# A change to a kernel

A Trainium2 kernel in raw Bass. Each change is traced through the code before it is run; then its result is given, and at the end why.

## The inputs

From the reference program:

~~~python
kernel_name = 'mk_adj_resnorm_d1_adj_256_c655f7'
_drawn_inputs = setup_inputs
def setup_inputs(seed: int = 0):
    np.random.seed(seed)
    _w = jnp.asarray
    def _rec_inputs():
        import jax
        import jax.numpy as jnp
        _gk = jax.random.key(seed)
        x = -0.0005207 + 1.001 * jax.random.normal(jax.random.fold_in(_gk, 1), (8, 2048, 256), jnp.float32)
        _a = jax.random.bernoulli(jax.random.fold_in(_gk, 2), 0.015625, (8, 2048, 2048))
        _a = jnp.logical_or(_a, jnp.swapaxes(_a, -1, -2))
        _a = jnp.logical_or(_a, jnp.eye(2048, dtype=bool))
        adj = _a.astype(jnp.int32)
        return x, adj
    x, adj = _rec_inputs()
    def _L0_gnn_setup():
        import jax, jax.numpy as jnp
        import numpy as np
        NEG_INF = -1000000000.0
        LRELU_ALPHA = 0.2
        key = jax.random.key(seed)
        k1, k2, k3, k4, k5 = jax.random.split(key, 5)
        B, N, Din, H, F = (8, 1024, 256, 4, 64)
        X = jax.random.normal(k1, (B, N, Din), dtype=jnp.float32)
        A = jax.random.randint(k2, (B, N, N), 0, 2).astype(jnp.int32)
        W = jax.random.normal(k3, (Din, H * F), dtype=jnp.float32) * np.sqrt(2.0 / (Din + H * F))
        a_src = jax.random.normal(k4, (H, F), dtype=jnp.float32) * np.sqrt(2.0 / (1 + F))
        a_dst = jax.random.normal(k5, (H, F), dtype=jnp.float32) * np.sqrt(2.0 / (1 + F))
        return {'X': X, 'A': A, 'W': W, 'a_src': a_src, 'a_dst': a_dst}
    _L0_gnn_all = _L0_gnn_setup()
    _L0_gnn_in = {k: v for k, v in _L0_gnn_all.items() if k in ('W', 'a_src', 'a_dst', )}
    del _L0_gnn_all
    return {
        "x": x,
        "adj": adj,
        "L0_gnn_W": _L0_gnn_in["W"],
        "L0_gnn_a_src": _L0_gnn_in["a_src"],
        "L0_gnn_a_dst": _L0_gnn_in["a_dst"],
    }
def setup_inputs(seed=0):
    import zlib
    import numpy as np
    out = dict(_drawn_inputs(seed))
    spreads = {}
    factors = {}
    for name, (base, spread) in spreads.items():
        noise = np.random.default_rng([zlib.crc32(name.encode()), seed]).standard_normal(out[name].shape)
        drawn = base * np.exp(spread * noise) if base else spread * noise
        out[name] = jnp.asarray(drawn.astype(out[name].dtype))
    for name, factor in factors.items():
        out[name] = (out[name] * factor).astype(out[name].dtype)
    return out
~~~

## The kernel

This version passes the check below. Parts that the changes do not touch are left out, as marked.

~~~python
import numpy as np
import concourse.bass as bass
from concourse import mybir
from contextlib import ExitStack
F32, F16, BF16 = mybir.dt.float32, mybir.dt.float16, mybir.dt.bfloat16
F8, I32, U8 = mybir.dt.float8e4, mybir.dt.int32, mybir.dt.uint8
ALU, ACT, AX = mybir.AluOpType, mybir.ActivationFunctionType, mybir.AxisListType
ON_SCALAR = (4, 3, 3, 3)
def gat_resnorm(nc, x, adj, w, a_src, a_dst, out):
    B, N, D = x.shape
    H, F = a_src.shape
    P = 128
    NK = N // (2 * P)
    NJ = 2 * NK
    HALF = N // 2
    NI = HALF // P
    C = F + 1
    UB = 2 * H
    NCH = NK // 2
    NP = NI // 2
    DC = D // P
    WC = D + 2 * H
    SLOPE = 0.2
    ONE = 8
    BIG = float(2.0 ** 100)
    VSCALE = float(2.0 ** 14)
    TINY = float(2.0 ** -80)
    ONES = ONE * 0x01010101
    x_pairs = x.rearrange("b (k p e) d -> b k p e d", p=P, e=2)
    out_pairs = out.rearrange("b (k p e) d -> b k p e d", p=P, e=2)
    adj_tiles = adj.rearrange("b (t p) j -> (b t) p j", p=P)
    s_rows = nc.dram_tensor("s_rows", (B, H, N), F32).ap()
    ctx = ExitStack()
    with ctx:
        def sb(name, shape, dt):
            return ctx.enter_context(nc.sbuf_tensor(name, shape, dt))
        def pb(name, shape, dt):
            return ctx.enter_context(nc.psum_tensor(name, shape, dt))
        def sem(name):
            return ctx.enter_context(nc.semaphore(name))
        pos = sb("pos", [P, 2, NK, 2 * HALF], U8)
        neg = sb("neg", [P, 2, NK, 2 * HALF], U8)
        sign = sb("sign", [P, 2, 2, 2 * HALF], U8)
        adjT = sb("adjT", [P, 2, NK, 2 * HALF], U8)
        adj_in = sb("adj_in", [P, 2, N], BF16)
        adj_code = sb("adj_code", [P, 2, N], U8)
        values = sb("values", [P, H, NJ, 2, 2 * C], F16)
        wh = sb("wh", [P, NJ, H, C], F32)
        sd = sb("sd", [P, 2 * H, NK, 2], F32)
        s_bc = sb("s_bc", [P, 2, HALF], F32)
        x_in = sb("x_in", [P, 2, 2, D], F32)
# ... lines 52 to 57 left out
        resid = sb("resid", [P, 2, 2, D], F32)
        expo = sb("expo", [P, 2, D], F32)
        scaled = sb("scaled", [P, NK, C], F32)
        wh_sum = sb("wh_sum", [P, 2, H, F], F32)
# ... lines 62 to 79 left out
        stats = small[:, 30:42].rearrange("p (t n) -> p t n", t=2)
        moments = small[:, 42:46].rearrange("p (t n) -> p t n", t=2)
        var_eps, rstd, minus_half = small[:, 46:48], small[:, 48:50], small[:, 50:52]
        sT = wh_sum[0:H * NK, 0, :, :].rearrange("p h f -> p (h f)").rearrange("p (n e) -> p n e", e=2)
        a_bc = values[:, 0, :, :, :].rearrange("p a b c -> p (a b c)").bitcast(F32)[:, 0:2 * H * F]
        a_prod = values[:, 1, :, :, :].rearrange("p a b c -> p (a b c)").bitcast(F32)[:, 0:H * F]
        acc = pb("acc", [P, 4, 512], F32)
# ... lines 87 to 95 left out
        resid_loaded = [sem(f"resid_loaded{i}") for i in range(2)]
        adj_loaded = [sem(f"adj_loaded{i}") for i in range(2)]
        s_stored = sem("s_stored")
# ... lines 99 to 101 left out
        adj_coded = sem("adj_coded")
        adj_turned = sem("adj_turned")
        adj_kept = sem("adj_kept")
        x_turned = sem("x_turned")
        x_kept = sem("x_kept")
        wh_made = sem("wh_made")
        wh_kept = sem("wh_kept")
# ... lines 109 to 115 left out
        sums_made = sem("sums_made")
        sums_kept = sem("sums_kept")
        sums_read = sem("sums_read")
        part_steps = sem("part_steps")
        recip_made = sem("recip_made")
        heads_made = sem("heads_made")
        value_steps = sem("value_steps")
        values_made = sem("values_made")
        tops_made = sem("tops_made")
        tops_shared = sem("tops_shared")
# ... lines 126 to 128 left out
        mean_made = sem("mean_made")
        fold_made = sem("fold_made")
        latched = sem("latched")
        wtop_latched = sem("wtop_latched")
        resid_less = sem("resid_less")
        elu_exp = sem("elu_exp")
        norm_steps = sem("norm_steps")
        rstd_made = sem("rstd_made")
        out_made = sem("out_made")
        NCONST = 9
        LEAD = 2
        NF = 9
        NS = 7
        NADD = NJ // 2 - 1
        def wait(eng, s, value):
            if not isinstance(value, int) or value > 0:
                eng.wait_ge(s, value)
        def apart(eng):
            eng.sem_inc(waits_passed, 1)
        def batches(eng, body):
            body(0, True, False)
            with eng.Fori(1, B - 1) as b:
                body(b, False, False)
            body(B - 1, False, True)
        X_SLOTS = range(3, 6)
        X_STEPS = len(X_SLOTS) * NI
        def x_step(q):
            return q * (X_STEPS - 4) // (NK - 1)
        def x_pairs_at(k, t, later):
            return [q for q in range(NK) if k in X_SLOTS and x_step(q) + later == NI * (k - X_SLOTS[0]) + t]
        block = ctx.enter_context(nc.Block())
        @block.sync
        def _(sp):
            def load_x(b, q):
                wait(sp, x_turned, NK * b + q - 1)
                apart(sp)
                sp.dma_start(x_in[:, q % 2, :, :], x_pairs[b, q, :, :, :]).then_inc(x_loaded[q % 2], 16)
            def load_s(b, k):
                u = UB * b + k
                if k == 0:
                    wait(sp, s_stored, 16 * (b + 1))
                    apart(sp)
                wait(sp, scalar_signs, NCH * (u - 1))
                apart(sp)
                wait(sp, vector_signs, (4 * NCH - sum(ON_SCALAR)) * (u - 1))
                apart(sp)
                half, h = k // H, k % H
                sp.dma_start(s_bc[:, k % 2, :],
                             s_rows[b, h:h + 1, half * HALF:(half + 1) * HALF].to_broadcast([P, HALF])
                             ).then_inc(s_loaded[k % 2], 16)
            def store_s(b):
                wait(sp, s_kept, b + 1)
                apart(sp)
                sp.dma_start(s_rows[b, :, :].rearrange("h (k n) -> (h k) n", k=NK),
                             wh_sum[0:H * NK, 0, :, :].rearrange("p h f -> p (h f)")).then_inc(s_stored, 16)
            def load_resid(b, k):
                wait(sp, out_stored[k % 2], 8 * (UB * b + k - k % 2))
                apart(sp)
                sp.dma_start(resid[:, k % 2, :, :], x_pairs[b, k, :, :, :]).then_inc(resid_loaded[k % 2], 16)
            def store_out(b, k):
                r = UB * b + k
                wait(sp, out_made, 2 * (r + 1))
                apart(sp)
                sp.dma_start(out_pairs[b, k, :, :, :], resid[:, k % 2, :, :]).then_inc(out_stored[k % 2], 16)
            for c in range(DC):
                sp.dma_start(w_aug[:, c, 0:D], w[c * P:(c + 1) * P, :]).then_inc(w_loaded, 16)
            for i, a in enumerate((a_src, a_dst)):
                sp.dma_start(a_bc[:, i * H * F:(i + 1) * H * F],
                             a.rearrange("(o h) f -> o (h f)", o=1).to_broadcast([P, H * F])
                             ).then_inc(w_loaded, 16)
            for q in range(NK):
                load_x(0, q)
            store_s(0)
            load_s(0, 0)
            load_s(0, 1)
            def slot(b, k, first, last):
                if k < UB - 2:
                    load_s(b, k + 2)
                elif not last:
                    if k == UB - 2:
                        store_s(b + 1)
                    load_s(b + 1, k + 2 - UB)
                if not (first and k < 5):
                    store_out(b if k >= 5 else b - 1, (k - 5) % UB)
                if not (first and k < 3):
                    load_resid(b if k >= 3 else b - 1, (k - 3) % UB)
                if not last:
                    for q in {2: (0, 1), 3: (2, 3, 4), 4: (5, 6, 7)}.get(k, ()):
                        load_x(b + 1, q)
            def body(b, first, last):
                for k in range(UB):
                    slot(b, k, first, last)
# ... lines 221 to 225 left out
            for i in range(2):
                sp.wait_ge(out_stored[i], 16 * UB * B // 2)
        @block.gpsimd
        def _(pool):
            def load_adj(n, i):
                wait(pool, adj_coded, n - 1)
                pool.dma_start(adj_in[:, i, :], adj_tiles[n, :, :]).then_inc(adj_loaded[i], 16)
            def value_step(b, h, i, after):
                g, t0 = i // 2, (i % 2) * NK
                step = 4 * (H * b + h) + i
                if i == 0:
                    wait(pool, factor_steps, NF * (b + 1))
                    if after is not None:
                        wait(pool, sums_made, NP * after)
                hi = values[:, h, t0:t0 + NK, g, 0:C]
                lo = values[:, h, t0:t0 + NK, g, C:2 * C]
                wait(pool, values_made, step)
                pool.tensor_tensor(scaled[:, :, :], wh[:, t0:t0 + NK, h, :],
                                   edge_n[:, g, h, t0:t0 + NK].unsqueeze(2).to_broadcast([P, NK, C]),
                                   ALU.mult).then_inc(value_steps, 1)
                wait(pool, value_steps, 2 * step + 1)
                apart(pool)
                pool.tensor_scalar(hi, scaled[:, :, :], 1.0, 0.0, ALU.mult, ALU.add).then_inc(value_steps, 1)
                wait(pool, value_steps, 2 * step + 2)
                pool.tensor_tensor(lo, scaled[:, :, :], hi, ALU.subtract).then_inc(values_made, 1)
            def share_tops(b):
                wait(pool, tops_made, 2 * (b + 1))
                apart(pool)
                pool.partition_all_reduce(top_all[:, :], top[:, :], P, bass.bass_isa.ReduceOp.max
                                          ).then_inc(tops_shared, 1)
            def add_wh(b):
                wait(pool, wh_kept, 2 * NK * (b + 1))
                wait(pool, s_stored, 16 * (b + 1))
                for i in range(NADD):
                    a = wh[:, 0:2, :, 0:F] if i == 0 else wh_sum[:, :, :, :]
                    wait(pool, wh_added, NADD * b + i)
                    pool.tensor_tensor(wh_sum[:, :, :, :], a, wh[:, 2 * i + 2:2 * i + 4, :, 0:F],
                                       ALU.add).then_inc(wh_added, 1)
            def latch(b):
                wait(pool, heads_made, UB * b)
                wait(pool, exps_made, 4 * (b + 1))
                wait(pool, fold_made, b + 1)
                wait(pool, part_steps, 3 * NP * UB * b)
                apart(pool)
                pool.tensor_scalar(alpha[:, :, :, :], alpha_next[:, :, :, :], 1.0, 0.0, ALU.mult, ALU.add
                                   ).then_inc(latched, 1)
                pool.tensor_scalar(fold[:, :, :], fold_next[:, :, :], 1.0, 0.0, ALU.mult, ALU.add
                                   ).then_inc(latched, 1)
                wait(pool, latched, 2 * (b + 1))
# ... lines 275 to 293 left out
            def finish_heads(b, k):
                half, h = k // H, k % H
                u = UB * b + k
                wait(pool, recip_made, 2 * (u + 1))
                wait(pool, out_made, 2 * (UB * b + half * H - H))
                pool.tensor_tensor(heads[:, half, :, h * F:(h + 1) * F], row[:, :, 0:F],
                                   recip_w[:, :].unsqueeze(2).to_broadcast([P, NI, F]), ALU.mult
                                   ).then_inc(heads_made, 1)
                wait(pool, heads_made, u + 1)
            def less_one(b, k):
                wait(pool, resid_loaded[k % 2], 8 * (UB * b + k - k % 2) + 16)
                apart(pool)
                pool.tensor_scalar(resid[:, k % 2, :, :], resid[:, k % 2, :, :], 1.0, -1.0, ALU.mult, ALU.add
                                   ).then_inc(resid_less, 1)
            def inv_std(b, k):
                r = UB * b + k
                wait(pool, norm_steps, NS * (r + 1))
                pool.tensor_tensor(rstd[:, :], var_eps[:, :], minus_half[:, :], ALU.pow).then_inc(rstd_made, 1)
# ... lines 312 to 319 left out
            for ident in (id32, id16):
                pool.affine_select(out=ident[:, :], in_=ident[:, :], compare_op=ALU.not_equal, fill=1.0, base=0,
                                   pattern=[[-1, P]], channel_multiplier=1).then_inc(consts_made, 1)
            for n in range(NI + 4):
                load_adj(n, n % 2)
            share_tops(0)
            add_wh(0)
            for i in range(4):
                value_step(0, 0, i, None)
            def slot(b, k, first, last):
                if not (first and k == 0):
                    finish_heads(b if k else b - 1, (k - 1) % UB)
                if k == 0:
                    latch(b)
                if not (first and k < 4):
                    less_one(b if k >= 4 else b - 1, (k - 4) % UB)
                for c in range(NP):
                    epilogue(b, k, c)
                    if k < H - 1:
                        value_step(b, k + 1, c, UB * b - H + k + 2)
                    if k == UB - 1 and not last:
                        value_step(b + 1, 0, c, UB * b + H + 1)
                    if c < 2 and (not last or k < H - 2):
                        load_adj(2 * NI * b + 2 * k + NI + 4 + c, c)
                    if c == 1 and k == UB - 2 and not last:
                        share_tops(b + 1)
                        add_wh(b + 1)
                if not (first and k < 4):
                    inv_std(b if k >= 4 else b - 1, (k - 4) % UB)
            def body(b, first, last):
                for k in range(UB):
                    slot(b, k, first, last)
            batches(pool, body)
            finish_heads(B - 1, UB - 1)
            for k in range(4, UB):
                less_one(B - 1, k)
                inv_std(B - 1, k)
        @block.scalar
        def _(act):
            def keep_xT(b, q):
                wait(act, x_turned, NK * b + q + 1)
                wait(act, wh_made, NK * b + q)
                act.activation(xT[:, :, :, :], xT_ps, ACT.Copy).then_inc(x_kept, 1)
            def keep_wh(b, q):
                wait(act, wh_made, NK * b + q + 1)
                if q == 0:
                    wait(act, values_made, 4 * H * b)
                    wait(act, wh_added, NADD * b)
                    wait(act, factor_steps, NF * b)
                    wait(act, d_flipped, b)
                    wait(act, s_turned, b)
                act.activation(wh[:, 2 * q:2 * q + 2, :, 0:F],
                               wh_ps[:, :, 0:D].rearrange("p e (h f) -> p e h f", h=H), ACT.Copy
                               ).then_inc(wh_kept, 1)
                act.activation(sd[:, :, q, :], wh_ps[:, :, D:WC].rearrange("p e c -> p c e"), ACT.Copy
                               ).then_inc(wh_kept, 1)
            def factor_exps(b):
                def f(n):
                    wait(act, factor_steps, NF * b + n)
                wait(act, latched, 2 * b)
                f(4)
                act.activation(edge[:, 0, :, :], shifted[:, :, :], ACT.Exp).then_inc(exps_made, 1)
                act.activation(edge[:, 1, :, :], shifted[:, :, :], ACT.Exp, scale=SLOPE).then_inc(exps_made, 1)
                f(7)
                act.activation(alpha_next[:, 0, :, :], above[:, 1, :, :], ACT.Exp, scale=1 - SLOPE
                               ).then_inc(exps_made, 1)
                act.activation(alpha_next[:, 1, :, :], above[:, 2, :, :], ACT.Exp, scale=SLOPE - 1
                               ).then_inc(exps_made, 1)
            def make_big(b):
                wait(act, wh_kept, 2 * NK * (b + 1))
                wait(act, scalar_signs, NCH * UB * b)
                act.activation(big_d[:, :, :, :], sd[:, H:2 * H, :, :], ACT.Copy, scale=BIG).then_inc(big_made, 1)
                wait(act, big_made, b + 1)
            def signs(b, k, c):
                h = k % H
                m = NCH * (UB * b + k) + c
                if c == 0:
                    wait(act, s_loaded[k % 2], 8 * (UB * b + k - k % 2) + 16)
                wait(act, masks_made, 2 * (m - 1))
                apart(act)
                for i in range(ON_SCALAR[c]):
                    kk, e = i // 2, i % 2
                    a = act.activation(sign[:, c % 2, kk, e:2 * HALF:2].bitcast(F8), s_bc[:, k % 2, :], ACT.Relu,
                                       bias=big_d[:, h, 2 * c + kk, e:e + 1], scale=BIG, saturate=False)
                a.then_inc(scalar_signs, 1)
            def keep_sums(b, k, c):
                m = NP * (UB * b + k) + c
                bank = (2 * c) % 4
                wait(act, sums_made, m + 1)
                wait(act, sums_read, m - 1)
                act.activation(sums[:, c % 2, :, :, :].rearrange("p t g n -> p t (g n)"),
                               acc[:, bank:bank + 2, 0:4 * C], ACT.Copy).then_inc(sums_kept, 1)
            def elu_part(b, k):
                half, c, r = k // H, k % H, UB * b + k
                wait(act, heads_made, UB * b + (half + 1) * H)
                wait(act, norm_steps, NS * (r - 1) + 2)
                act.activation(expo[:, :, :], heads[:, half, 2 * c:2 * c + 2, :], ACT.Exp).then_inc(elu_exp, 1)
            for q in range(NK):
                keep_xT(0, q)
                keep_wh(0, q)
            make_big(0)
            factor_exps(0)
            for c in range(NCH):
                signs(0, 0, c)
            for c in range(LEAD):
                signs(0, 1, c)
            def slot(b, k, first, last):
                for c in range(NCH):
                    ahead = k + 1 + (c + LEAD) // NCH
                    if ahead == UB and c + LEAD == NCH and not last:
                        make_big(b + 1)
                    if ahead < UB:
                        signs(b, ahead, (c + LEAD) % NCH)
                    elif not last:
                        signs(b + 1, ahead - UB, (c + LEAD) % NCH)
                    if not last:
                        for t in (2 * c, 2 * c + 1):
                            for q in x_pairs_at(k, t, 3):
                                keep_wh(b + 1, q)
                            for q in x_pairs_at(k, t, 1):
                                keep_xT(b + 1, q)
                    keep_sums(b, k, c)
                    if c == 3 and k == UB - 2 and not last:
                        factor_exps(b + 1)
                    if c == 2 and not (first and k < 4):
                        elu_part(b if k >= 4 else b - 1, (k - 4) % UB)
            def body(b, first, last):
                for k in range(UB):
                    slot(b, k, first, last)
            batches(act, body)
            for k in range(4, UB):
                elu_part(B - 1, k)
        @block.vector
        def _(dve):
            def code_adj(n, i):
                wait(dve, adj_loaded[i], 8 * (n - i) + 16)
                wait(dve, adj_turned, n - 1)
                dve.tensor_scalar(adj_code[:, i, :], adj_in[:, i, :], 0.0, float(ONE - 1),
                                  ALU.is_gt, ALU.add).then_inc(adj_coded, 1)
            def keep_adj(n, g, half, t):
                wait(dve, adj_turned, n + 1)
                wait(dve, masks_made, 2 * NCH * H * (g - 1))
                dve.tensor_copy(adjT[:, half, :, 2 * t * P:2 * (t + 1) * P].bitcast(I32),
                                adj_ps[:, :, :].bitcast(I32)).then_inc(adj_kept, 1)
            def keep_s(b):
                wait(dve, s_turned, b + 1)
                wait(dve, mean_made, b)
                dve.tensor_copy(sT.rearrange("p n e -> p e n"), sT_ps).then_inc(s_kept, 1)
            def tops(b):
                wait(dve, wh_kept, 2 * NK * (b + 1))
                wait(dve, tops_shared, b)
                dve.tensor_reduce(top[:, 0:H], sd[:, H:2 * H, :, :], AX.XY, ALU.max).then_inc(tops_made, 1)
                dve.tensor_reduce(top[:, H:H + 1], wh[:, :, :, 0:F], AX.XYZ, ALU.max,
                                  apply_absolute_value=True).then_inc(tops_made, 1)
            def factors(b):
                n = [0]
                def step(ins):
                    n[0] += 1
                    ins.then_inc(factor_steps, 1)
                    wait(dve, factor_steps, NF * b + n[0])
                s = sd[:, 0:H, :, :].rearrange("p h k e -> p h (k e)")
                d = sd[:, H:2 * H, :, :].rearrange("p h k e -> p h (k e)")
                D_bc = top_all[:, 0:H].unsqueeze(2).to_broadcast([P, H, NJ])
                wait(dve, tops_shared, b + 1)
                wait(dve, wtop_latched, b)
                step(dve.tensor_scalar(w_top[:, 0:1], top_all[:, H:H + 1], 1e-30, None, ALU.max))
                step(dve.reciprocal(w_top[:, 1:2], w_top[:, 0:1]))
                step(dve.tensor_scalar(w_top[:, 2:3], w_top[:, 1:2], VSCALE, None, ALU.mult))
                step(dve.tensor_tensor(shifted[:, :, :], d, D_bc, ALU.subtract))
                step(dve.tensor_tensor(above[:, 0, :, :], s, D_bc, ALU.add))
                step(dve.tensor_scalar(above[:, 1, :, :], above[:, 0, :, :], 0.0, None, ALU.min))
                step(dve.tensor_scalar(above[:, 2, :, :], above[:, 0, :, :], 0.0, None, ALU.max))
            def factors_end(b):
                dve.tensor_scalar(wh[:, :, :, F], ones[:, :].rearrange("p (j h) -> p j h", h=H), w_top[:, 0:1], None,
                                  ALU.mult).then_inc(factor_steps, 1)
                wait(dve, exps_made, 4 * b + 2)
                wait(dve, values_made, 4 * H * b)
                dve.tensor_scalar(edge_n[:, :, :, :], edge[:, :, :, :], w_top[:, 2:3], None, ALU.mult
                                  ).then_inc(factor_steps, 1)
            def make_fold(b):
                wait(dve, mean_made, b + 1)
                wait(dve, latched, 2 * b)
                dve.tensor_scalar(fold_next[:, :, 0:F], wh_ps[:, 1, 0:H * F].rearrange("p (h f) -> p h f", h=H),
                                  w_top[:, 1:2], None, ALU.mult).then_inc(fold_made, 1)
            def flip_d(b):
                wait(dve, vector_signs, (4 * NCH - sum(ON_SCALAR)) * UB * b)
                dve.tensor_scalar(neg_d[:, :, :, :], sd[:, H:2 * H, :, :], -1.0, None, ALU.mult
                                  ).then_inc(d_flipped, 1)
                wait(dve, d_flipped, b + 1)
            def signs(b, k, c):
                h = k % H
                m = NCH * (UB * b + k) + c
                if c == 0:
                    wait(dve, s_loaded[k % 2], 8 * (UB * b + k - k % 2) + 16)
                for i in range(ON_SCALAR[c], 4):
                    kk, e = i // 2, i % 2
                    wait(dve, masks_made, 2 * (m - 1))
                    dve.tensor_scalar(sign[:, c % 2, kk, e:2 * HALF:2], s_bc[:, k % 2, :],
                                      neg_d[:, h, 2 * c + kk, e:e + 1], float(ONE), ALU.is_gt, ALU.mult
                                      ).then_inc(vector_signs, 1)
# ... lines 520 to 528 left out
                def words(t):
                    return t.rearrange("p k n -> p (k n)").bitcast(I32)
# ... lines 531 to 548 left out
            def norm_start(b, k):
                half, c, i, r = k // H, k % H, k % 2, UB * b + k
                n = [0]
                def step(ins):
                    n[0] += 1
                    ins.then_inc(norm_steps, 1)
                wait(dve, elu_exp, r + 1)
                wait(dve, resid_less, r + 1)
                res = resid[:, i, :, :]
                step(dve.scalar_tensor_tensor(expo[:, :, :], expo[:, :, :], 1.0, res, ALU.min, ALU.add))
                wait(dve, norm_steps, NS * r + 1)
                step(dve.scalar_tensor_tensor(res, heads[:, half, 2 * c:2 * c + 2, :], 0.0, expo[:, :, :],
                                              ALU.max, ALU.add))
                wait(dve, norm_steps, NS * r + 2)
                for t in range(2):
                    step(dve.bn_stats(stats[:, t, :], resid[:, i, t, :]))
                wait(dve, norm_steps, NS * r + 4)
                apart(dve)
                for t in range(2):
                    step(dve.bn_aggr(moments[:, t, :], stats[:, t, :]))
                wait(dve, norm_steps, NS * r + 6)
                wait(dve, rstd_made, r)
                step(dve.tensor_scalar(var_eps[:, :], moments[:, :, 1], 1e-5, None, ALU.add))
# ... lines 572 to 588 left out
                                      ).then_inc(waug_made, 1)
                    done += 2
            for n in range(NI):
                code_adj(n, n % 2)
                if n:
                    keep_adj(n - 1, 0, 0, n - 1)
            keep_adj(NI - 1, 0, 0, NI - 1)
            for n in range(NI, NI + 2):
                code_adj(n, n % 2)
            for n in range(NI, NI + 2):
                keep_adj(n, 1, 1, n - NI)
                code_adj(n + 2, n % 2)
            keep_s(0)
            tops(0)
            flip_d(0)
# ... lines 604 to 609 left out
            def slot(b, k, first, last):
                more = not (last and k == UB - 1)
                nb, nk = (b, k + 1) if k < UB - 1 else (b + 1, 0)
                turn = not last or k < H - 1
                code = not last or k < H - 2
                n0 = 2 * NI * b + 2 * k + NI + 2
                g = 2 * nb + nk // H + 1
                half, t0 = (nk // H + 1) % 2, 2 * (nk % H)
                if k == UB - 1 and more:
                    flip_d(nb)
                for c in range(NCH):
                    if more:
                        signs(nb, nk, c)
                        masks(nb, nk, c)
                    if c == 0 and not (first and k == 0):
                        make_recip(b if k else b - 1, (k - 1) % UB)
                    if c == 0 and k == 0:
                        latch_top(b)
                    if c == 0 and not (first and k < 5):
                        norm_end(b if k >= 5 else b - 1, (k - 5) % UB)
                    if c == 1 and turn:
                        keep_adj(n0, g, half, t0)
                    if c == 3 and not (first and k < 4):
                        norm_start(b if k >= 4 else b - 1, (k - 4) % UB)
                    if c == 3 and turn:
                        keep_adj(n0 + 1, g, half, t0 + 1)
                    if c in (2, 3) and code:
                        code_adj(n0 + c, c % 2)
                    if k == UB - 2 and not last:
                        if c == 0:
                            keep_s(b + 1)
                            tops(b + 1)
                        if c == 2:
                            factors(b + 1)
                    if k == UB - 1 and not last and c == 0:
                        factors_end(b + 1)
                    if k == UB - 1 and not last and c == 2:
                        make_fold(b + 1)
            def body(b, first, last):
                for k in range(UB):
                    slot(b, k, first, last)
# ... lines 651 to 656 left out
        @block.tensor
        def _(pe):
            def turn_adj(n, i):
                wait(pe, adj_coded, n + 1)
                wait(pe, adj_kept, n)
                for kk in range(NK):
                    t = pe.transpose(adj_ps[:, kk, :],
                                     adj_code[:, i, 2 * P * kk:2 * P * (kk + 1)].bitcast(BF16), id16[:, :])
                t.then_inc(adj_turned, 1)
            def turn_x(b, q):
                wait(pe, x_loaded[q % 2], 16 * (NK // 2 * b + q // 2 + 1))
                wait(pe, x_kept, NK * b + q)
                for e in range(2):
                    for c in range(DC):
                        t = pe.transpose(xT_ps[:, e, c, :], x_in[:, q % 2, e, c * P:(c + 1) * P], id32[:, :])
                t.then_inc(x_turned, 1)
            def project(b, q):
                wait(pe, x_kept, NK * b + q + 1)
                wait(pe, wh_kept, 2 * (NK * b + q))
                if q == 0:
                    wait(pe, fold_made, b)
                for e in range(2):
                    for c in range(DC):
                        t = pe.matmul(wh_ps[:, e, 0:WC], xT[:, e, c, :], w_aug[:, c, :],
                                      start=(c == 0), stop=(c == DC - 1))
                t.then_inc(wh_made, 1)
            def turn_s(b):
                wait(pe, wh_kept, 2 * NK * (b + 1))
                for e in range(2):
                    t = pe.transpose(sT_ps[:, e, :], sd[:, 0:H, :, e].rearrange("p h k -> p (h k)"), id32[:, :])
                t.then_inc(s_turned, 1)
            def mean(b):
                wait(pe, wh_added, NADD * (b + 1))
                for t in range(2):
                    m = pe.matmul(wh_ps[:, 1, 0:H * F], mean_w[:, :], wh_sum[:, t, :, :].rearrange("p h f -> p (h f)"),
                                  start=(t == 0), stop=(t == 1))
                m.then_inc(mean_made, 1)
            def row_tile(b, k, t):
                h = k % H
                m = NP * (UB * b + k) + t // 2
                if t == 0:
                    wait(pe, masks_made, 2 * NCH * (UB * b + k + 1))
                    wait(pe, values_made, 4 * (H * b + h + 1))
                if t % 2 == 0:
                    wait(pe, sums_kept, m - 1)
                    apart(pe)
                for g, mask in enumerate((pos, neg)):
                    rows = mask[:, k % 2, :, :].rearrange("p k (q n r e) -> p k q r e n", n=P, r=2, e=2)
                    for j in range(NJ):
                        i = pe.matmul(acc[:, t % 4, 2 * C * g:2 * C * (g + 1)],
                                      rows[:, j // 2, t // 2, t % 2, j % 2, :].bitcast(F8),
                                      values[:, h, j, g, :], start=(j == 0), stop=(j == NJ - 1))
                if t % 2:
                    i.then_inc(sums_made, 1)
# ... lines 711 to 720 left out
            def slot(b, k, first, last):
                for t in range(NI):
                    if not last:
                        for q in x_pairs_at(k, t, 2):
                            project(b + 1, q)
                        for q in x_pairs_at(k, t, 0):
                            turn_x(b + 1, q)
                    if t == 0 and k == UB - 2 and not last:
                        turn_s(b + 1)
                    if t == 3 and k == UB - 1 and not last:
                        mean(b + 1)
                    row_tile(b, k, t)
                    if t in (2, 5) and (not last or k < H - 1):
                        n = 2 * NI * b + 2 * k + NI + 2 + (t == 5)
                        turn_adj(n, int(t == 5))
            def body(b, first, last):
                for k in range(UB):
                    slot(b, k, first, last)
            batches(pe, body)
_INS = ['x', 'adj', 'L0_gnn_W', 'L0_gnn_a_src', 'L0_gnn_a_dst']
def kernel(**inputs):
# ... lines 742 to 747 left out
    for name in _INS:
        a = _np.ascontiguousarray(inputs[name])
        arrays[f"in_{name}_dram"] = a
        args.append(nc.dram_tensor(f"in_{name}_dram", a.shape, _mybir.dt.from_np(a.dtype), kind="ExternalInput").ap())
    shape = inputs['x'].shape
    args.append(nc.dram_tensor("out_0_dram", shape, _mybir.dt.float32, kind="ExternalOutput").ap())
# ... lines 754 to 757 left out
~~~

## The check

Each version is built for the chip and then run in the instruction-level simulator with its race detector on. The run must end, and the outputs must be finite and agree with the reference within bounds. A version can fail by a data race, a semaphore race, a deadlock, NaN or inf, wrong values, a read of memory that it has not written, or a refusal by the build. The simulator fills memory that was never written with NaN and refuses most reads of bytes that still belong to an earlier tile.

## Change 1, to the kernel above

~~~diff
--- before.py
+++ after.py
@@ -42,7 +42,7 @@
         neg = sb("neg", [P, 2, NK, 2 * HALF], U8)
         sign = sb("sign", [P, 2, 2, 2 * HALF], U8)
         adjT = sb("adjT", [P, 2, NK, 2 * HALF], U8)
-        adj_in = sb("adj_in", [P, 2, N], BF16)
+        adj_in = sb("adj_in", [P, 2, N // 2], I32)
         adj_code = sb("adj_code", [P, 2, N], U8)
         values = sb("values", [P, H, NJ, 2, 2 * C], F16)
         wh = sb("wh", [P, NJ, H, C], F32)
@@ -80,7 +80,7 @@
         stats = small[:, 30:42].rearrange("p (t n) -> p t n", t=2)
         moments = small[:, 42:46].rearrange("p (t n) -> p t n", t=2)
         var_eps, rstd, minus_half = small[:, 46:48], small[:, 48:50], small[:, 50:52]
-        sT = wh_sum[0:H * NK, 0, :, :].rearrange("p h f -> p (h f)").rearrange("p (n e) -> p n e", e=2)
+        sT = x_in[0:H * NK, 0, 0, :].rearrange("p (n e) -> p n e", e=2)
         a_bc = values[:, 0, :, :, :].rearrange("p a b c -> p (a b c)").bitcast(F32)[:, 0:2 * H * F]
         a_prod = values[:, 1, :, :, :].rearrange("p a b c -> p (a b c)").bitcast(F32)[:, 0:H * F]
         acc = pb("acc", [P, 4, 512], F32)
@@ -119,7 +119,8 @@
         part_steps = sem("part_steps")
         recip_made = sem("recip_made")
         heads_made = sem("heads_made")
-        value_steps = sem("value_steps")
+        values_scaled = sem("values_scaled")
+        highs_made = sem("highs_made")
         values_made = sem("values_made")
         tops_made = sem("tops_made")
         tops_shared = sem("tops_shared")
@@ -130,7 +131,6 @@
         fold_made = sem("fold_made")
         latched = sem("latched")
         wtop_latched = sem("wtop_latched")
-        resid_less = sem("resid_less")
         elu_exp = sem("elu_exp")
         norm_steps = sem("norm_steps")
         rstd_made = sem("rstd_made")
@@ -150,17 +150,27 @@
             with eng.Fori(1, B - 1) as b:
                 body(b, False, False)
             body(B - 1, False, True)
-        X_SLOTS = range(3, 6)
-        X_STEPS = len(X_SLOTS) * NI
+        X_START = NI * 2 + NI // 2
+        X_STEPS = 3 * NI
         def x_step(q):
             return q * (X_STEPS - 4) // (NK - 1)
         def x_pairs_at(k, t, later):
-            return [q for q in range(NK) if k in X_SLOTS and x_step(q) + later == NI * (k - X_SLOTS[0]) + t]
+            return [q for q in range(NK) if x_step(q) + later == NI * k + t - X_START]
+        V_START = NCH * (UB - 2) + 2
+        def value_step_at(b, k, c, first, last):
+            if k < H:
+                n = NCH * (UB + k) + c - V_START
+                return None if first or n >= 4 * H else (b, n // 4, n % 4)
+            n = NCH * k + c - V_START
+            return None if last or n < 0 else (b + 1, n // 4, n % 4)
         block = ctx.enter_context(nc.Block())
         @block.sync
         def _(sp):
             def load_x(b, q):
                 wait(sp, x_turned, NK * b + q - 1)
+                apart(sp)
+                if q == 0:
+                    wait(sp, s_stored, 16 * b)
                 apart(sp)
                 sp.dma_start(x_in[:, q % 2, :, :], x_pairs[b, q, :, :, :]).then_inc(x_loaded[q % 2], 16)
             def load_s(b, k):
@@ -180,7 +190,7 @@
                 wait(sp, s_kept, b + 1)
                 apart(sp)
                 sp.dma_start(s_rows[b, :, :].rearrange("h (k n) -> (h k) n", k=NK),
-                             wh_sum[0:H * NK, 0, :, :].rearrange("p h f -> p (h f)")).then_inc(s_stored, 16)
+                             x_in[0:H * NK, 0, 0, :]).then_inc(s_stored, 16)
             def load_resid(b, k):
                 wait(sp, out_stored[k % 2], 8 * (UB * b + k - k % 2))
                 apart(sp)
@@ -196,25 +206,42 @@
                 sp.dma_start(a_bc[:, i * H * F:(i + 1) * H * F],
                              a.rearrange("(o h) f -> o (h f)", o=1).to_broadcast([P, H * F])
                              ).then_inc(w_loaded, 16)
+            def load_adj(n, i):
+                wait(sp, adj_coded, 2 * (n - 1) + i + 1)
+                apart(sp)
+                sp.dma_start(adj_in[:, i, :], adj_tiles[n, :, i * (N // 2):(i + 1) * (N // 2)]
+                             ).then_inc(adj_loaded[i], 16)
             for q in range(NK):
                 load_x(0, q)
+                load_adj(q, 0)
+                load_adj(q, 1)
+            for n in range(NI, NI + 4):
+                load_adj(n, 0)
+                load_adj(n, 1)
             store_s(0)
             load_s(0, 0)
             load_s(0, 1)
+            load_adj(NI + 4, 0)
+            load_adj(NI + 4, 1)
             def slot(b, k, first, last):
                 if k < UB - 2:
                     load_s(b, k + 2)
                 elif not last:
-                    if k == UB - 2:
-                        store_s(b + 1)
                     load_s(b + 1, k + 2 - UB)
                 if not (first and k < 5):
                     store_out(b if k >= 5 else b - 1, (k - 5) % UB)
                 if not (first and k < 3):
                     load_resid(b if k >= 3 else b - 1, (k - 3) % UB)
-                if not last:
-                    for q in {2: (0, 1), 3: (2, 3, 4), 4: (5, 6, 7)}.get(k, ()):
-                        load_x(b + 1, q)
+                for i in range(4):
+                    n = 2 * NI * b + 2 * k + NI + 5 + i // 2
+                    if not last or 2 * NI * (B - 1) + 2 * k + NI + 5 + i // 2 < 2 * NI * B:
+                        load_adj(n, i % 2)
+                    if not last and i % 2:
+                        for q in {(1, 1): (0,), (1, 3): (1,), (2, 3): (2, 3), (3, 1): (4,),
+                                  (3, 3): (5,), (4, 1): (6, 7)}.get((k, i), ()):
+                            load_x(b + 1, q)
+                if k == UB - 3 and not last:
+                    store_s(b + 1)
             def body(b, first, last):
                 for k in range(UB):
                     slot(b, k, first, last)
@@ -227,37 +254,32 @@
                 sp.wait_ge(out_stored[i], 16 * UB * B // 2)
         @block.gpsimd
         def _(pool):
-            def load_adj(n, i):
-                wait(pool, adj_coded, n - 1)
-                pool.dma_start(adj_in[:, i, :], adj_tiles[n, :, :]).then_inc(adj_loaded[i], 16)
-            def value_step(b, h, i, after):
+            def scale_values(b, h, i):
                 g, t0 = i // 2, (i % 2) * NK
                 step = 4 * (H * b + h) + i
                 if i == 0:
                     wait(pool, factor_steps, NF * (b + 1))
-                    if after is not None:
-                        wait(pool, sums_made, NP * after)
-                hi = values[:, h, t0:t0 + NK, g, 0:C]
-                lo = values[:, h, t0:t0 + NK, g, C:2 * C]
                 wait(pool, values_made, step)
                 pool.tensor_tensor(scaled[:, :, :], wh[:, t0:t0 + NK, h, :],
                                    edge_n[:, g, h, t0:t0 + NK].unsqueeze(2).to_broadcast([P, NK, C]),
-                                   ALU.mult).then_inc(value_steps, 1)
-                wait(pool, value_steps, 2 * step + 1)
-                apart(pool)
-                pool.tensor_scalar(hi, scaled[:, :, :], 1.0, 0.0, ALU.mult, ALU.add).then_inc(value_steps, 1)
-                wait(pool, value_steps, 2 * step + 2)
-                pool.tensor_tensor(lo, scaled[:, :, :], hi, ALU.subtract).then_inc(values_made, 1)
+                                   ALU.mult).then_inc(values_scaled, 1)
+            def low_values(b, h, i):
+                g, t0 = i // 2, (i % 2) * NK
+                step = 4 * (H * b + h) + i
+                wait(pool, highs_made, step + 1)
+                pool.tensor_tensor(values[:, h, t0:t0 + NK, g, C:2 * C], scaled[:, :, :],
+                                   values[:, h, t0:t0 + NK, g, 0:C], ALU.subtract).then_inc(values_made, 1)
             def share_tops(b):
                 wait(pool, tops_made, 2 * (b + 1))
                 apart(pool)
                 pool.partition_all_reduce(top_all[:, :], top[:, :], P, bass.bass_isa.ReduceOp.max
                                           ).then_inc(tops_shared, 1)
-            def add_wh(b):
-                wait(pool, wh_kept, 2 * NK * (b + 1))
-                wait(pool, s_stored, 16 * (b + 1))
-                for i in range(NADD):
+            def add_wh(b, adds):
+                for i in adds:
                     a = wh[:, 0:2, :, 0:F] if i == 0 else wh_sum[:, :, :, :]
+                    wait(pool, wh_kept, 2 * (NK * b + i + 2))
+                    if i == 0:
+                        wait(pool, mean_made, b)
                     wait(pool, wh_added, NADD * b + i)
                     pool.tensor_tensor(wh_sum[:, :, :, :], a, wh[:, 2 * i + 2:2 * i + 4, :, 0:F],
                                        ALU.add).then_inc(wh_added, 1)
@@ -300,11 +322,6 @@
                                    recip_w[:, :].unsqueeze(2).to_broadcast([P, NI, F]), ALU.mult
                                    ).then_inc(heads_made, 1)
                 wait(pool, heads_made, u + 1)
-            def less_one(b, k):
-                wait(pool, resid_loaded[k % 2], 8 * (UB * b + k - k % 2) + 16)
-                apart(pool)
-                pool.tensor_scalar(resid[:, k % 2, :, :], resid[:, k % 2, :, :], 1.0, -1.0, ALU.mult, ALU.add
-                                   ).then_inc(resid_less, 1)
             def inv_std(b, k):
                 r = UB * b + k
                 wait(pool, norm_steps, NS * (r + 1))
@@ -320,30 +337,29 @@
             for ident in (id32, id16):
                 pool.affine_select(out=ident[:, :], in_=ident[:, :], compare_op=ALU.not_equal, fill=1.0, base=0,
                                    pattern=[[-1, P]], channel_multiplier=1).then_inc(consts_made, 1)
-            for n in range(NI + 4):
-                load_adj(n, n % 2)
+            add_wh(0, range(NADD))
             share_tops(0)
-            add_wh(0)
-            for i in range(4):
-                value_step(0, 0, i, None)
+            for h in range(H):
+                for i in range(4):
+                    scale_values(0, h, i)
+                    low_values(0, h, i)
             def slot(b, k, first, last):
                 if not (first and k == 0):
                     finish_heads(b if k else b - 1, (k - 1) % UB)
                 if k == 0:
                     latch(b)
-                if not (first and k < 4):
-                    less_one(b if k >= 4 else b - 1, (k - 4) % UB)
                 for c in range(NP):
+                    v = value_step_at(b, k, c, first, last)
+                    if v:
+                        scale_values(*v)
+                    if k == UB - 3 and c == 3 and not last:
+                        share_tops(b + 1)
                     epilogue(b, k, c)
-                    if k < H - 1:
-                        value_step(b, k + 1, c, UB * b - H + k + 2)
-                    if k == UB - 1 and not last:
-                        value_step(b + 1, 0, c, UB * b + H + 1)
-                    if c < 2 and (not last or k < H - 2):
-                        load_adj(2 * NI * b + 2 * k + NI + 4 + c, c)
-                    if c == 1 and k == UB - 2 and not last:
-                        share_tops(b + 1)
-                        add_wh(b + 1)
+                    if v:
+                        low_values(*v)
+                    if not last:
+                        adds = {(4, 0): (0, 1, 2), (5, 0): (3, 4), (5, 3): (5,), (6, 0): (6,)}.get((k, c), ())
+                        add_wh(b + 1, adds)
                 if not (first and k < 4):
                     inv_std(b if k >= 4 else b - 1, (k - 4) % UB)
             def body(b, first, last):
@@ -352,7 +368,6 @@
             batches(pool, body)
             finish_heads(B - 1, UB - 1)
             for k in range(4, UB):
-                less_one(B - 1, k)
                 inv_std(B - 1, k)
         @block.scalar
         def _(act):
@@ -414,13 +429,22 @@
                 wait(act, heads_made, UB * b + (half + 1) * H)
                 wait(act, norm_steps, NS * (r - 1) + 2)
                 act.activation(expo[:, :, :], heads[:, half, 2 * c:2 * c + 2, :], ACT.Exp).then_inc(elu_exp, 1)
+            def high_values(b, h, i):
+                g, t0 = i // 2, (i % 2) * NK
+                step = 4 * (H * b + h) + i
+                wait(act, values_scaled, step + 1)
+                if i == 0:
+                    wait(act, sums_made, NP * (UB * b - H + h + 1))
+                act.activation(values[:, h, t0:t0 + NK, g, 0:C], scaled[:, :, :], ACT.Copy).then_inc(highs_made, 1)
             for q in range(NK):
                 keep_xT(0, q)
                 keep_wh(0, q)
             make_big(0)
             factor_exps(0)
-            for c in range(NCH):
-                signs(0, 0, c)
+            for h in range(H):
+                for i in range(4):
+                    high_values(0, h, i)
+                signs(0, 0, h)
             for c in range(LEAD):
                 signs(0, 1, c)
             def slot(b, k, first, last):
@@ -438,8 +462,11 @@
                                 keep_wh(b + 1, q)
                             for q in x_pairs_at(k, t, 1):
                                 keep_xT(b + 1, q)
+                    v = value_step_at(b, k, c, first, last)
+                    if v:
+                        high_values(*v)
                     keep_sums(b, k, c)
-                    if c == 3 and k == UB - 2 and not last:
+                    if c == 0 and k == UB - 2 and not last:
                         factor_exps(b + 1)
                     if c == 2 and not (first and k < 4):
                         elu_part(b if k >= 4 else b - 1, (k - 4) % UB)
@@ -451,11 +478,12 @@
                 elu_part(B - 1, k)
         @block.vector
         def _(dve):
-            def code_adj(n, i):
-                wait(dve, adj_loaded[i], 8 * (n - i) + 16)
-                wait(dve, adj_turned, n - 1)
-                dve.tensor_scalar(adj_code[:, i, :], adj_in[:, i, :], 0.0, float(ONE - 1),
-                                  ALU.is_gt, ALU.add).then_inc(adj_coded, 1)
+            def code_adj(n, i, half):
+                wait(dve, adj_loaded[half], 16 * (n + 1))
+                if half == 0:
+                    wait(dve, adj_turned, n - 1)
+                dve.tensor_scalar(adj_code[:, i, half * (N // 2):(half + 1) * (N // 2)], adj_in[:, half, :],
+                                  0.0, float(ONE - 1), ALU.is_gt, ALU.add).then_inc(adj_coded, 1)
             def keep_adj(n, g, half, t):
                 wait(dve, adj_turned, n + 1)
                 wait(dve, masks_made, 2 * NCH * H * (g - 1))
@@ -463,7 +491,7 @@
                                 adj_ps[:, :, :].bitcast(I32)).then_inc(adj_kept, 1)
             def keep_s(b):
                 wait(dve, s_turned, b + 1)
-                wait(dve, mean_made, b)
+                wait(dve, x_turned, NK * (b + 1))
                 dve.tensor_copy(sT.rearrange("p n e -> p e n"), sT_ps).then_inc(s_kept, 1)
             def tops(b):
                 wait(dve, wh_kept, 2 * NK * (b + 1))
@@ -553,7 +581,7 @@
                     n[0] += 1
                     ins.then_inc(norm_steps, 1)
                 wait(dve, elu_exp, r + 1)
-                wait(dve, resid_less, r + 1)
+                wait(dve, resid_loaded[i], 8 * (UB * b + k - i) + 16)
                 res = resid[:, i, :, :]
                 step(dve.scalar_tensor_tensor(expo[:, :, :], expo[:, :, :], 1.0, res, ALU.min, ALU.add))
                 wait(dve, norm_steps, NS * r + 1)
@@ -589,15 +617,18 @@
                                       ).then_inc(waug_made, 1)
                     done += 2
             for n in range(NI):
-                code_adj(n, n % 2)
+                code_adj(n, n % 2, 0)
+                code_adj(n, n % 2, 1)
                 if n:
                     keep_adj(n - 1, 0, 0, n - 1)
             keep_adj(NI - 1, 0, 0, NI - 1)
             for n in range(NI, NI + 2):
-                code_adj(n, n % 2)
+                code_adj(n, n % 2, 0)
+                code_adj(n, n % 2, 1)
             for n in range(NI, NI + 2):
                 keep_adj(n, 1, 1, n - NI)
-                code_adj(n + 2, n % 2)
+                code_adj(n + 2, n % 2, 0)
+                code_adj(n + 2, n % 2, 1)
             keep_s(0)
             tops(0)
             flip_d(0)
@@ -633,18 +664,18 @@
                         norm_start(b if k >= 4 else b - 1, (k - 4) % UB)
                     if c == 3 and turn:
                         keep_adj(n0 + 1, g, half, t0 + 1)
-                    if c in (2, 3) and code:
-                        code_adj(n0 + c, c % 2)
+                    if code:
+                        code_adj(n0 + 2 + c // 2, c // 2, c % 2)
+                    if k == UB - 3 and c == 2 and not last:
+                        keep_s(b + 1)
+                        tops(b + 1)
                     if k == UB - 2 and not last:
                         if c == 0:
-                            keep_s(b + 1)
-                            tops(b + 1)
-                        if c == 2:
                             factors(b + 1)
-                    if k == UB - 1 and not last and c == 0:
-                        factors_end(b + 1)
-                    if k == UB - 1 and not last and c == 2:
-                        make_fold(b + 1)
+                        if c == 1:
+                            factors_end(b + 1)
+                        if c == 3:
+                            make_fold(b + 1)
             def body(b, first, last):
                 for k in range(UB):
                     slot(b, k, first, last)
@@ -657,7 +688,7 @@
         @block.tensor
         def _(pe):
             def turn_adj(n, i):
-                wait(pe, adj_coded, n + 1)
+                wait(pe, adj_coded, 2 * (n + 1))
                 wait(pe, adj_kept, n)
                 for kk in range(NK):
                     t = pe.transpose(adj_ps[:, kk, :],
@@ -725,9 +756,9 @@
                             project(b + 1, q)
                         for q in x_pairs_at(k, t, 0):
                             turn_x(b + 1, q)
-                    if t == 0 and k == UB - 2 and not last:
+                    if t == 5 and k == UB - 3 and not last:
                         turn_s(b + 1)
-                    if t == 3 and k == UB - 1 and not last:
+                    if t == 3 and k == UB - 2 and not last:
                         mean(b + 1)
                     row_tile(b, k, t)
                     if t in (2, 5) and (not last or k < H - 1):
~~~

### Trace

1. The hunks in order.
 - adj_in: `[P, 2, N // 2]` I32, used as two column halves.
 - sT moves from wh_sum to x_in slot 0, partitions 0 to 31.
 - value_steps splits into values_scaled and highs_made; resid_less goes.
 - x_pairs_at is shifted to start at step 20; value_step_at is new.
 - sync: load_x(b,0) waits s_stored, store_s has a new source and place, load_adj arrives.
 - gpsimd: scale_values and low_values, add_wh split up, less_one gone, share_tops earlier.
 - scalar: high_values new, factor_exps at c == 0 of slot 6.
 - vector: code_adj by halves; keep_s and tops in slot 5; factors, factors_end and make_fold in slot 6.
 - tensor: turn_adj counts double, turn_s at slot 5 t=5, mean at slot 6 t=3.
 Sizes: NK=8, NI=8, NJ=16, NCH=NP=4, UB=8, C=65, NADD=7, HALF=1024.

2. adj_in. Both shapes take 8192 bytes per partition. The old load cast int32 to bf16, and the Trainium skill's DMA page ties a cast to the GpSimd queue. The new one goes int32 to I32 on sync with no cast, so it is legal. VectorE converts an integer input to fp32, and `is_gt` then add 7 gives 7 or 8 as before.

3. Load and code counters. Tile n, half i is coded as increment 2n+i+1 of adj_coded. `wait(sp, adj_coded, 2 * (n - 1) + i + 1)` therefore means that half i of tile n-1 has been read. For n=0 the values are -1 and 0, so nothing is waited for. That consumer had waited `16 * (n + 1)` with its own n, so each adj_loaded has one DMA in flight and no count can be filled by another transfer. adj_code slot: code of n waits adj_turned n-1, meaning tile n-2 is turned; half 1 follows on the same engine. turn_adj waits 2(n+1), both halves.

4. Tile numbering. Sync prologue loads 0..12; slot k of b loads 16b+2k+13 and +14. VectorE slot k codes 16b+2k+12 and +13. In the last batch the guard keeps n < 128: k=0 gives 125 and 126, k=1 gives 127. VectorE codes 124..127 in k=0,1, and 124 was loaded by b=6, k=7 (96+14+14). The sets match.

5. Does coding at c=0 hang? With n0=2k+10, code(n0+2) waits adj_turned n0+1, PE's t=2 of slot k. PE up to t=2 needs masks of unit k (VectorE slot k-1), sums_kept 4u, and adj_kept n0 from slot k-1. At c=2, code(n0+3) waits for t=5, which needs keep_adj(n0) from c=1. Signs and masks of each c precede code, so scalar can advance. No cycle there.

6. x schedule. x_step is 0,2,5,8,11,14,17,20, so turn_x falls at 20,22,25,28,31,34,37,40, project at +2, keep_xT at +1, keep_wh at +3 (last 43 = slot 5, t=3). The tightest place is slot 5: project q=7 at t=2 needs keep_xT at scalar c=0, which needs signs(6,2), hence masks (6,0), issued before VectorE's code at c=0. Sync: load_x 6 in slot 4 follows load_adj(21,1), which waits code(20,1) at c=1, reached after PE t=2; turn_x 6 is at t=5. load_x 7 waits turn 5 at t=2. It proceeds.

7. sT in x_in. keep_s writes slot 0 after `wait(dve, x_turned, NK * (b + 1))`, so all transposes have read x_in and all loads have landed. store_s waits s_kept. The next load_x(b+1,0) waits s_stored 16(b+1), covering that store. D=256 equals N/NK, so `[32,256]` matches "(h k) n". store_s at the end of slot 5 waits keep_s in VectorE slot 5 c=2, and load_s(b+1,0) follows in slot 6.

8. Does mean lose an order? The old add_wh waited s_stored, so mean came after keep_s; that wait is gone. wh_sum no longer holds sT, and add 0 waits mean_made b, so wh_sum is safe. Where sT_ps lies in PSUM is left out. Should it share a bank with wh_ps, row_tile(6,0) on PE, before mean, waits masks of unit 6, whose c=3 mask follows keep_s on the FIFO VectorE queue. Should it share with xT_ps, turn_x(b+2,0) waits x_loaded, whose load waited s_stored.

9. add_wh counts. Add i reads pair q=i+1, and 2(8b+i+2) is exactly wh_kept through q=i+1. Slots (4,0), (5,0), (5,3), (6,0) follow keeps at 31, 37, 40, 43. All seven appear once, matching NADD. mean at slot 6 t=3 needs add 6 after epilogue(6,0); finish_heads before it needs make_recip, ahead of code at c=0. It moves.

10. Values. n runs 0,1 in slot 6 c=2,3; 2..5 in slot 7; 6..9, 10..13, 14..15 in the next slots 0..2. Sixteen steps, once each. high_values at i=0 waits sums_made 4(8b-4+h+1), the end of unit (b-1, 4+h), the last reader. low_values waits highs_made, and the next scale_values waits values_made, so scaled is protected both ways. row_tile(b,1) needs step 8, made at slot 0 c=1. In each c, scale comes before epilogue on gpsimd and high before keep_sums on scalar: no cycle.

11. factors at slot 6 c=0 waits tops_shared from gpsimd slot 5 c=3, which waits tops at VectorE slot 5 c=2. factor_exps in scalar slot 6 c=0 takes f(4) and f(7); factors_end at c=1 then gets exps_made 4(b+1)+2. edge_n and the F column of wh are rewritten after keep_wh q=0 had waited values_made, so old readers are done. make_fold at c=3 follows mean at t=3; project q=0 still waits fold_made.

12. less_one. Dropping -1 shifts every element of a row by one constant. bn_stats/bn_aggr give a variance that does not change and a mean that shifts alike. norm_end is partly left out; a normalization by that mean cancels the shift. The wait moves to resid_loaded with the same 16-count formula.

13. Prologue. Sync interleaves load_x(q) and load_adj(q), so PE's first turns must interleave too: were all turn_x placed first, code(2) behind keep_adj(0) would block load_adj(3) and load_x(4). PE's prologue is left out. Likewise, scalar's high_values before signs(0,0,0) needs factors_end(0) before masks(0,0) in VectorE's left-out lines. Neither is shown to be wrong.

14. Weighing: printed counters all close. The riskiest new access is keep_s into x_in, closed by `wait(dve, x_turned, NK * (b + 1))` and by `wait(sp, s_stored, 16 * b)`. What remains is a deadlock from the unseen prologue order. The forecast is a pass.

Verdict before the run: it passes the check (chance of passing: 77 in 100).

### Result

The version passed the check.

## Why change 1 passed

A near version deadlocked:

~~~text
DeadlockException: Deadlock detected!
simulate(): machine quiescent with 7 timeline(s) still parked — deadlock:
  Core 0: DVE waits for PE, PE waits for SP, SP waits for DVE.
  The program has branches, so an instruction said to be still to come may never run.
  Core 0: DVE is stuck at I-4861 (TensorScalarPtr, kernel.py:485): adj_turned (Sem116) is 19 and must be >= 20. PE I-8338 (Matmult, kernel.py:694) would add 1, but comes 45 instructions after I-8292, where PE is stuck; 28 more instructions would add to it.
[cut]
~~~

From that version to this one:

~~~diff
--- before.py
+++ after.py
@@ -238,6 +238,6 @@
                         load_adj(n, i % 2)
                     if not last and i % 2:
-                        for q in {(1, 1): (0,), (1, 3): (1,), (2, 3): (2, 3), (3, 3): (4, 5),
-                                  (4, 3): (6, 7)}.get((k, i), ()):
+                        for q in {(1, 1): (0,), (1, 3): (1,), (2, 3): (2, 3), (3, 1): (4,),
+                                  (3, 3): (5,), (4, 1): (6, 7)}.get((k, i), ()):
                             load_x(b + 1, q)
                 if k == UB - 3 and not last:
~~~

The place nearest to breaking is sync's single queue, where batch 1's x loads stand among adjacency loads that wait for VectorE. The line that keeps it right is `(3, 3): (5,), (4, 1): (6, 7)`.

In slot 4 of batch 0, `load_x(1, 6)` then follows `load_adj(21, 1)`. That load waits for adj_coded 42, so tile 20 must be coded. Coding tile 20 needs adj_turned 19, which PE reaches at t=2. PE needs x pair 6 only at t=5.

The near version had `(4, 3): (6, 7)`. There load 6 also follows `load_adj(22, 0)`, which waits for adj_coded 43, the first half of tile 21. That half is coded at c=2 and needs adj_turned 20, which is `turn_adj(19)` at t=5. PE issues it after `turn_x(1, 6)`, whose load has not been issued.

The message shows this ring: DVE waits for PE, PE for SP, SP for DVE, with adj_turned 19 where 20 is needed. It does not print the waits of PE and SP, but the code fixes them: between `turn_adj(18)` and `turn_adj(19)` the only PE wait on SP is the x_loaded wait of `turn_x(1, 6)`, and with tile 20 coded and tile 21 not, SP stands at `load_adj(22, 0)`. The rule comes from the code and the message: a wait on an in-order queue holds back everything behind it.

The trace in hindsight. The forecast was right. Step 6 decided it: load 6 "follows load_adj(21,1), which waits code(20,1) at c=1", while turn_x 6 is at t=5. Recounted: tile 21 is 2·4+13, the wait is 2·20+1+1=42, and turn 6 falls at 20+17=37, slot 4, t=5.

Step 8's bank placement, step 12's norm_end and step 13's prologue rested on left-out lines. The run settles the prologue order as free of deadlock, and the unseen bank placement and normalization as passing in the simulator; it settles nothing about a chip. Step 14 named keep_s as the riskiest access; the near version failed instead at the load order step 6 had closed.

To carry over. When loads with separate consumers are merged onto one in-order DMA queue, check for each load that every wait ahead of it can be met without the instruction that needs that load. Count this at the slot and sub-step where each consumer stands.
